# A change to a kernel

A Trainium2 kernel in raw Bass. Each change is traced through the code before it is run; then its result is given, and at the end why.

## The inputs

From the reference program:

~~~python
kernel_name = 'mk_conv_attn_hybrid_d2_conv_nchw256_r4_bcb2ce'
~~~

The reference program's inputs, by name, type and shape:

~~~text
x: float32 [16, 64, 16, 16]
L0_conv_w0: float32 [64, 64, 1, 1]
L0_conv_b0: float32 [64]
L0_conv_w1: float32 [128, 16, 3, 3]
L0_conv_b1: float32 [128]
L0_conv_w2: float32 [64, 32, 1, 1]
L0_conv_b2: float32 [64]
L0_conv_w3: float32 [128, 32, 1, 1]
L0_conv_b3: float32 [128]
L0_conv_weight: float32 [64, 64]
L1_attn_fc_w: float32 [64, 64]
L1_attn_fc_b: float32 [64]
L1_attn_score_w: float32 [64]
L1_ffn_Wr: float32 [64, 8]
L1_ffn_br: float32 [8]
L1_ffn_W1: float32 [8, 64, 64]
L1_ffn_b1: float32 [8, 64]
L1_ffn_g1: float32 [8, 64]
L1_ffn_be1: float32 [8, 64]
L1_ffn_m1: float32 [8, 64]
L1_ffn_v1: float32 [8, 64]
L1_ffn_W2: float32 [8, 64, 64]
L1_ffn_b2: float32 [8, 64]
L1_ffn_g2: float32 [8, 64]
L1_ffn_be2: float32 [8, 64]
L1_ffn_m2: float32 [8, 64]
L1_ffn_v2: float32 [8, 64]
L1_ffn_Wo: float32 [8, 64, 64]
L1_ffn_bo: float32 [8, 64]
~~~

## The kernel

This version passes the check below. Parts that the changes do not touch are left out, as marked.

~~~python
from contextlib import ExitStack
import concourse.bass as bass
from concourse import mybir
ALU = mybir.AluOpType
ACT = mybir.ActivationFunctionType
F32 = mybir.dt.float32
F32R = mybir.dt.float32r
AX_X, AX_XY = mybir.AxisListType.X, mybir.AxisListType.XY
P = 128
B, C, S = 16, 64, 16
PIX = S * S
HALF_PIX = PIX // 2
PAIRS = B // 2
NK = 2
PK = PAIRS // NK
# ... lines 16 to 20 left out
E, HID = 8, 64
EP = E // 2
Q = 2
STRIP = 32
NQ = 4
STRIPS = NQ
PQ = PAIRS // NQ
BQ = B // NQ
# ... lines 29 to 31 left out
COLS = dict(
    gn1=P, w0=P, b0=1, gn2=P, b1=2, ident=P, gn3=P, gna=C, w2=2 * C, b2=1, w3=4 * P, weight=2 * C,
    fc=P, fcb=1, score=2, wr=E, br=Q * E, ffn1=EP * P, ffn2=EP * P, ffo=EP * C,
    bn=5 * 3 * EP, swap=2 * P, ident2=C, centre=P,
)
ROW_COLS = dict(sel=Q * EP * P, bo=Q * P)
def columns(cols=COLS):
    at, out = 0, {}
    for name, n in cols.items():
        out[name] = (at, at + n)
# ... lines 42 to 60 stand in the diff
    row_where, n_rows = columns(ROW_COLS)
    n_early = where["b1"][1]
    x_pairs = x.rearrange("(b h) c y x -> b (h c) (y x)", h=2)
    out_pairs = out.rearrange("(b h) c y x -> b (h c) (y x)", h=2)
    with ExitStack() as ctx:
        def sb(name, shape, dt=F32):
            return ctx.enter_context(nc.sbuf_tensor(name, shape, dt))
        def sem(name):
            return ctx.enter_context(nc.semaphore(name))
        par = sb("par", [P, n_params])
        def w(name, rows=P):
            a, b = where[name]
            return par[0:rows, a:b]
        row_par = sb("row_par", [STRIPS * STRIP, n_rows])
        def r_(name, strip=0):
            a, b = row_where[name]
            return row_par[strip * STRIP:(strip + 1) * STRIP, a:b]
        xin = sb("xin", [P, PAIRS, PIX])
        xnorm = sb("xnorm", [P, PAIRS, PIX])
        act0 = sb("act0", [P, PAIRS, PIX])
        norm0 = sb("norm0", [P, PAIRS, PIX])
        pad = sb("pad", [P, PAIRS, PAD, PAD])
        y = sb("y", [P, B, PIX])
        x1 = sb("x1", [P, PAIRS, PIX])
# ... lines 85 to 90 stand in the diff
        def by_quarter(t):
            return t[:].rearrange("p (k i) n -> p k (i n)", k=NQ)
        hch = by_quarter(xnorm)
        qch = by_quarter(act0)
        xn2 = hn
        res = act0
# ... lines 97 to 100 left out
        held += twos(norm0, 4) + y_blocks[0:4]
        held += y_blocks[4:8] + twos(xin, 4)
        held += twos(xnorm, 4) + [square[:, k].rearrange("p q b c -> p (q b c)") for k in range(NQ)]
        w1 = sb("w1", [P, TAPS, C])
# ... lines 105 to 110 left out
        wb = sb("wb", [P, Q, EP, P])
        minus_half = sb("minus_half", [P, 32])
        warm = sb("warm", [P, 512], mybir.dt.bfloat16)
        small_names = {}
        def tile(name, rows, *dims):
# ... lines 116 to 118 left out
            if name not in small_names:
                small_names[name] = sb("s_" + name, [P, n])
# ... lines 121 to 123 left out
            if len(dims) == 3:
                return t.rearrange("p (a b c) -> p a b c", a=dims[0], b=dims[1])
            return t
        bank = [ctx.enter_context(nc.psum_tensor(f"bank{i}", [P, 512], F32)) for i in range(8)]
# ... lines 128 to 139 stand in the diff
            "early_params_loaded", "params_loaded", "conv1_w_loaded", "rows_loaded", "out_stored")
        x_loaded = [sem(f"x_loaded_{n}") for n in range(PAIRS // 2)]
        vector_done = sem("vector_done")
        small_ready = sem("small_ready")
        small_free = sem("small_free")
        var_ready = sem("var_ready")
        rstd_ready = sem("rstd_ready")
        stats_ready = sem("stats_ready")
        pads_zeroed, consts_ready, warm_ready, ones_ready = sem_list("pads_zeroed", "consts_ready", "warm_ready", "ones_ready")
        spread1_ready = sem("spread1_ready")
        scales_folded = sem("scales_folded")
        xnorm_ready, conv0_done, act0_ready = sem_list("xnorm_ready", "conv0_done", "act0_ready")
        pad_ready, conv1_done, y_ready = sem_list("pad_ready", "conv1_done", "y_ready")
        window_tanh_ready = sem("window_tanh_ready")
        y_squared = sem("y_squared")
        gn3_shift_ready, y_normalised, gated_y_ready = sem_list("gn3_shift_ready", "y_normalised", "gated_y_ready")
        outconv_done, gn4_shift_ready, x_scaled, x1_ready = sem_list("outconv_done", "gn4_shift_ready", "x_scaled", "x1_ready")
# ... lines 157 to 163 stand in the diff
        xs_ready = sem("xs_ready")
        logits_ready, wexp_ready, wt_ready = sem_list("logits_ready", "wexp_ready", "wt_ready")
        spread_done, wb_ready = sem_list("spread_done", "wb_ready")
        z1_done, h1_ready, h1_by_dve, z2_done = sem_list("z1_done", "h1_ready", "h1_by_dve", "z2_done")
        h2_ready = sem("h2_ready")
        weighed = sem("weighed")
        mlp_done, res_ready = sem_list("mlp_done", "res_ready")
        def positions(names, without=()):
            found = [s for s in ORDER if s[0] in names and s not in without]
            return {s: i + 1 for i, s in enumerate(found)}
        SMALL_AT = positions({"gn1", "gn2", "s1row", "s2row", "gn3", "w2", "gna", "w3", "gn4", "score", "logits", "wt", "wb"}, {("wb", 1)})
        given = positions({"gn1", "gn2", "gn3", "win", "gna", "wan", "gn4"})
# ... lines 176 to 182 stand in the diff
                at += 1
                VAR_AT[part, k] = at
                var_tiles[part, k] = (f"{part}v{k}", rows, cols)
        def rstd(name):
            n, rows, cols = var_tiles[name]
            return tile(n + "r", rows, cols)
        def pairs_of(k):
            return slice(k * PQ, (k + 1) * PQ)
        def by_pixel_half(t, k):
            return t[:, pairs_of(k), :].rearrange("p i (q n) -> p q i n", q=Q)
        def flat(bank_):
            return bank_[:].rearrange("p (q i n) -> p q i n", q=Q, i=PQ)
        def image(k, i):
            return bank[CHAIN[k]][:, i * PIX:(i + 1) * PIX]
        def tokens(k):
            return bank[CHAIN[k]][:].rearrange("p (b c) -> p b c", c=C)
        def merged(t, k):
            return t[:, k].rearrange("p q b c -> p (q b) c")
# ... lines 201 to 204 left out
        def context_at(k, q, t):
            return 2 * (k * BQ + t - 1) + q + 1
# ... lines 207 to 209 left out
        def _(sp):
            for n in range(PAIRS // 2):
                pairs = slice(2 * n, 2 * n + 2)
                sp.dma_start(xin[:, pairs, :], x_pairs[pairs].rearrange("b p n -> p b n")).then_inc(x_loaded[n], 16)
# ... lines 214 to 217 left out
            for k in range(NQ):
                sp.wait_ge(res_ready, k + 1)
                sp.dma_start(out_pairs[pairs_of(k)].rearrange("b p n -> p b n"), res[:, pairs_of(k), :]).then_inc(out_stored, 16)
            sp.wait_ge(out_stored, 16 * NQ)
        @block.gpsimd
        def _(pool):
            G = nc.gpsimd
            def power(name):
                n, rows, cols = var_tiles[name]
                pool.wait_ge(var_ready, VAR_AT[name])
                G.tensor_tensor(rstd(name), tile(n, rows, cols), minus_half[0:rows, 0:cols], ALU.pow).then_inc(rstd_ready, 1)
            G.memset(warm[:], 0.0).then_inc(warm_ready, 1)
            G.memset(minus_half[:], -0.5).then_inc(consts_ready, 1)
            G.memset(ones[:], 1.0).then_inc(ones_ready, 1)
            for k in range(NK):
                G.memset(pad[:, k * PK:(k + 1) * PK], 0.0).then_inc(pads_zeroed, 1)
            pool.wait_ge(consts_ready, 1)
            for name, k in ORDER:
                if name == "gn1f":
                    power(("gn1", k))
                elif name == "bn":
                    power(("bnv", k))
                elif name in ("gn2f", "gn3f", "gnaf", "gn4f"):
                    power((name[:-1], k))
                elif name in ("ln1", "ln2"):
                    power((name, k))
        @block.scalar
        def _(act):
# ... lines 246 to 256 stand in the diff
                A.activation(y[:, 2 * u:2 * u + 2, :], bank[CONV1[k][2 * j + h]][:].rearrange("p (b n) -> p b n", b=2),
                             ACT.Silu, bias=w("b1")[:, j:j + 1]).then_inc(y_ready, 1)
            def square_sums(u):
                act.wait_ge(y_ready, u + 1)
                k, s = u // 2, 2 * (u % 2)
                for i in range(2):
                    A.activation(more[:, u, i * PIX:(i + 1) * PIX], y[:, 2 * u + i, :], ACT.Square,
                                 accum_out=tile(f"wsum{k}", P, 2, BQ)[:, 1, s + i:s + i + 1]).then_inc(y_squared, 1)
            def window_tanh(k):
                act.wait_ge(small_free, SMALL_AT["w2", k])
                A.activation(tile(f"wth{k}", C, BQ * WIN), tile(f"wh{k}", C, BQ * WIN), ACT.Tanh).then_inc(window_tanh_ready, 1)
            def normalise_y(k):
                act.wait_ge(gn3_shift_ready, k + 1)
                r, nb = rstd(("gn3", k)), tile(f"gn3v{k}nb", P, BQ)
                for b in range(BQ):
                    img = y[:, k * BQ + b, :]
                    A.activation(img, img, ACT.Identity, bias=nb[:, b:b + 1], scale=r[:, b:b + 1]).then_inc(y_normalised, 1)
            def scale_residual(k):
                act.wait_ge(gn4_shift_ready, k + 1)
                r, nb = rstd(("gn4", k)), tile(f"gn4v{k}nb", P, PQ)
                for i in range(PQ):
                    A.activation(x1[:, k * PQ + i, :], image(k, i), ACT.Identity, bias=nb[:, i:i + 1],
                                 scale=r[:, i:i + 1]).then_inc(x_scaled, 1)
            def radix_tanh(k):
                act.wait_ge(small_ready, SMALL_AT["w3", k])
                A.activation(tile(f"wt{k}", P, BQ * WIN), bank[SMALL][:, 0:BQ * WIN], ACT.Tanh, scale=0.5).then_inc(small_free, 1)
# ... lines 283 to 288 stand in the diff
            def fc_tanh(n):
                act.wait_ge(fc_done, n + 1)
                A.activation(qch[:, n, :], bank[CHAIN[n]][:], ACT.Tanh, bias=w("fcb")).then_inc(qch_ready, 1)
            def attention_exps(k):
                act.wait_ge(exps_in, k + 1)
# ... lines 294 to 300 stand in the diff
            def spread_first_scales():
                act.wait_ge(scales_folded, 1)
                for v in range(2):
                    for e in range(EP):
                        A.activation(spread1[:, v, e, :], w("ident"), ACT.Copy,
                                     scale=tile("bns", P, 3 * EP)[:, v * EP + e:v * EP + e + 1]).then_inc(spread1_ready, 1)
            def relu1(m):
# ... lines 308 to 311 left out
                for h in range(2):
                    if (m, h) not in ON_DVE:
                        col = h * EP + e
                        A.activation(h1[(2 * m + h) % 4][:], bank[Z1[h]][:], ACT.Relu,
                                     bias=tile("bnb", P, 3 * EP)[:, col:col + 1]).then_inc(h1_ready, 1)
            def relu2(m):
                act.wait_ge(z2_done, m + 1)
                col = 2 * EP + units[2 * m][1]
                for h in range(2):
                    A.activation(held[2 * m + h], bank[Z2[h]][:], ACT.Relu,
                                 bias=tile("bnb", P, 3 * EP)[:, col:col + 1]).then_inc(h2_ready, 1)
            def route():
                act.wait_ge(logits_ready, 1)
                A.activation(tile("wexp", P, Q * E), tile("lg", P, Q * E), ACT.Exp).then_inc(wexp_ready, 1)
            def weights_copy(q):
# ... lines 327 to 333 stand in the diff
            act.wait_ge(early_params_loaded, 16)
            for name, k in ORDER:
                if name in stages:
                    stages[name](k)
                elif name == "logits":
                    route()
        @block.vector
        def _(dve):
# ... lines 342 to 347 left out
            def each(t, rows, n, width):
                return t.rearrange("p (b o) -> p b o", o=1).broadcast_to([rows, n, width])
            def group_finish(name, n, rows=P):
# ... lines 351 to 356 left out
                V.scalar_tensor_tensor(tile(t, rows, n), ms[:, 1, :], EPS, sq, ALU.add, ALU.subtract).then_inc(var_ready, 1)
            def group_shift(name, n, rows=P, signal=None, unit=1.0):
                t, _, _ = var_tiles[name]
                dve.wait_ge(rstd_ready, VAR_AT[name])
                ins = V.scalar_tensor_tensor(tile(t + "nb", rows, n), tile(t + "ms", rows, 2, n)[:, 0, :], -unit, rstd(name), ALU.mult, ALU.mult)
                if signal is None:
                    step(ins)
                else:
                    ins.then_inc(signal, 1)
                    dve.wait_ge(signal, name[1] + 1)
                return rstd(name), tile(t + "nb", rows, n)
            def channel_stats(name, source, n, arrived=None):
                t, _, _ = var_tiles[name]
                raw = tile(t + "raw", P, n, 6)
                for i in range(n):
                    if arrived is not None:
                        arrived(i)
                    ins = V.bn_stats(raw[:, i, :], source(i))
                step(ins)
                parts = raw.rearrange("p n (a t) -> p n a t", a=2)
                V.scalar_tensor_tensor(parts[:, :, :, 0], parts[:, :, :, 1], float(HALF_PIX), parts[:, :, :, 1],
                                       ALU.mult, ALU.mult).then_inc(stats_ready, 1)
            def moments_finish(name, n):
                t, _, _ = var_tiles[name]
                ms, sq = tile(t + "ms", P, 2, n), tile(t + "sq", P, n)
                sums = bank[SMALL][:, 0:6 * n].rearrange("p (n a t) -> p n a t", n=n, a=2)
                dve.wait_ge(small_ready, SMALL_AT[name])
                V.tensor_reduce(ms[:, 0, :], sums[:, :, :, 1], AX_X, ALU.add)
                V.tensor_reduce(ms[:, 1, :], sums[:, :, :, 0:3:2], AX_XY, ALU.add).then_inc(small_free, 1)
                dve.wait_ge(small_free, SMALL_AT[name])
                step(V.scalar_tensor_tensor(sq, ms[:, 0, :], float(HALF_PIX) ** 2, ms[:, 0, :], ALU.mult, ALU.mult))
# ... lines 388 to 408 stand in the diff
                dve.wait_ge(params_loaded, 16)
                bn = w("bn").rearrange("p (a e) -> p a e", a=5)
                V.tensor_scalar(tile("bnvv0", P, 3 * EP), bn[:, 4, :], BN_EPS, None, ALU.add).then_inc(var_ready, 1)
            def fold_weights():
                bn = w("bn").rearrange("p (a e) -> p a e", a=5)
                bns, bnb = tile("bns", P, 3 * EP), tile("bnb", P, 3 * EP)
                dve.wait_ge(rstd_ready, VAR_AT["bnv", 0])
                V.tensor_tensor(bns, bn[:, 1, :], rstd(("bnv", 0)), ALU.mult)
                step(V.tensor_tensor(bnb, bn[:, 0, :], bn[:, 3, :], ALU.subtract))
                diag = tile("diag", P, EP, C)
                for e in range(EP):
                    V.tensor_scalar(diag[:, e, :], w("ident2"), bns[:, 2 * EP + e:2 * EP + e + 1], None, ALU.mult)
                step(V.tensor_tensor(bnb, bnb, bns, ALU.mult))
                V.tensor_tensor(bnb, bnb, bn[:, 2, :], ALU.add).then_inc(scales_folded, 1)
                V.tensor_scalar(b2half[:], w("b2", C), 0.5, None, ALU.mult)
                w3 = w("w3", C + 1).rearrange("p (a s m) -> p a s m", a=2, s=2)
# ... lines 425 to 432 left out
            def scale_first_layer():
                dve.wait_ge(small_ready, SMALL_AT["s1row", 0])
                V.tensor_tensor(f1s[:].rearrange("p e m -> p (e m)"), w("ffn1"), bank[SMALL][:], ALU.mult).then_inc(small_free, 1)
            def scale_second_layer():
                dve.wait_ge(small_ready, SMALL_AT["s2row", 0])
                V.tensor_tensor(f2s[:].rearrange("p v e m -> p (v e m)"), w("ffn2"), bank[SMALL][:], ALU.mult).then_inc(small_free, 1)
# ... lines 439 to 444 left out
            def gn3_stats(k):
                dve.wait_ge(y_squared, BQ * (k + 1))
                sums = tile(f"wst{k}", P, BQ, WIN)
                V.tensor_reduce(tile(f"wsum{k}", P, 2, BQ)[:, 0, :], sums, AX_X, ALU.add).then_inc(stats_ready, 1)
# ... lines 449 to 452 left out
            def window_in(k):
                r, nb = group_shift(("gn3", k), BQ, signal=gn3_shift_ready)
# ... lines 455 to 457 left out
                V.tensor_tensor(a, a, each(nb, P, BQ, WIN), ALU.add).then_inc(stats_ready, 1)
            def window_half(k):
                dve.wait_ge(small_ready, SMALL_AT["w2", k])
                V.tensor_scalar(tile(f"wh{k}", C, BQ * WIN), bank[SMALL][0:C, 0:BQ * WIN], 0.5, b2half[:, 0:1],
                                ALU.mult, ALU.add).then_inc(small_free, 1)
            def window_norm_stats(k):
# ... lines 464 to 468 left out
                V.tensor_reduce(tile(f"wr{k}", C, 2 * BQ), wa.rearrange("p a (b n) -> p (a b) n", n=WIN), AX_X,
                                ALU.add).then_inc(stats_ready, 1)
            def window_normalise(k):
                r, nb = group_shift(("gna", k), BQ, C)
# ... lines 473 to 475 left out
                V.tensor_tensor(an, an, each(nb, C, BQ, WIN), ALU.add).then_inc(stats_ready, 1)
            def gate_y(k):
                g = tile(f"gate{k}", P, BQ * 2, S)
                dve.wait_ge(small_free, SMALL_AT["w3", k])
# ... lines 480 to 483 left out
                V.tensor_tensor(yk, yk, g.rearrange("p n (o x) -> p n o x", o=1).broadcast_to([P, BQ * 2, 8, S]),
                                ALU.mult).then_inc(gated_y_ready, 1)
            def gn4_stats(k):
                channel_stats(("gn4", k), lambda i: image(k, i), PQ, lambda i: dve.wait_ge(outconv_done, k + 1))
            def residual1(k):
                group_shift(("gn4", k), PQ, signal=gn4_shift_ready, unit=HALF_PIX)
                for i in range(PQ):
                    dve.wait_ge(x_scaled, PQ * k + i + 1)
                    V.tensor_tensor(x1[:, k * PQ + i, :], x1[:, k * PQ + i, :], xin[:, k * PQ + i, :], ALU.add).then_inc(x1_ready, 1)
            def layer_norm_stats(name, n):
                dve.wait_ge(square_ready if name == "ln1" else square2_ready, n + 1)
                sq = tile(f"{name}sq{n}", P, Q * BQ)
                step(V.tensor_reduce(sq, merged(square, n), AX_X, ALU.add))
# ... lines 497 to 503 stand in the diff
                e = bank[SMALL][:, 0:Q * BQ].rearrange("p (q b) -> p q b", q=Q)
                for q in range(Q):
                    ins = V.tensor_tensor_scan(runmax[:, q, t0 + 1:t1 + 1], tile("lowest", P, BQ), e[:, q], runmax[:, q, t0:t0 + 1], ALU.max, ALU.max)
# ... lines 507 to 510 left out
            def attend(k):
# ... lines 512 to 518 left out
                V.tensor_tensor(a_, ex[:, 0], runsum[:, :, t0:t1], ALU.mult)
                step(V.reciprocal(inv, runsum[:, :, t0 + 1:t1 + 1]))
                V.tensor_tensor(b_, ex[:, 1], inv, ALU.mult)
                step(V.tensor_tensor(a_, a_, inv, ALU.mult))
                step(V.tensor_tensor(merged(ctxs, k), merged(hn, k), each(tile(f"coefb{k}", P, Q * BQ), P, Q * BQ, C), ALU.mult))
            def scan_context(k):
                a_ = tile(f"coefa{k}", P, Q, BQ)
                for t in range(BQ):
                    if k == t == 0:
                        continue
                    for q in range(Q):
                        before = ctxs[:, k, q, t - 1] if t else ctxs[:, k - 1, q, BQ - 1]
                        if context_at(k, q, t - 1) > 0:
# ... lines 532 to 542 stand in the diff
                if k == 0:
                    V.tensor_tensor(total, xs[:, k, :, 0, :], xs[:, k, :, 1, :], ALU.add).then_inc(xsum_ready, 1)
                else:
                    dve.wait_ge(xsum_ready, k)
                    V.tensor_tensor(part, xs[:, k, :, 0, :], tile(f"xsum{k - 1}", P, Q, P), ALU.add).then_inc(pairs_added, 1)
                    dve.wait_ge(pairs_added, k)
                    V.tensor_tensor(total, part, xs[:, k, :, 1, :], ALU.add).then_inc(xsum_ready, 1)
            def relu1(m):
                if (m, 1) in ON_DVE:
# ... lines 552 to 555 left out
                    V.tensor_scalar(h1[(2 * m + 1) % 4][:], bank[Z1[1]][:], tile("bnb", P, 3 * EP)[:, col:col + 1], 0.0,
                                    ALU.add, ALU.max).then_inc(h1_by_dve, 1)
            def routing_weights():
                dve.wait_ge(small_ready, SMALL_AT["logits", 0])
                lg, mx = tile("lg", P, Q, E), tile("lmax", P, Q)
                V.scalar_tensor_tensor(lg, bank[SMALL][:, 0:Q * E].rearrange("p (q e) -> p q e", q=Q), 1.0 / B,
                                       w("br").rearrange("p (q e) -> p q e", q=Q), ALU.mult, ALU.add).then_inc(small_free, 1)
                dve.wait_ge(small_free, SMALL_AT["logits", 0])
                step(V.tensor_reduce(mx, lg, AX_X, ALU.max))
                V.tensor_tensor(lg, lg, each(mx, P, Q, E), ALU.subtract).then_inc(logits_ready, 1)
# ... lines 566 to 570 left out
                for s in range(STRIPS):
                    V.tensor_tensor(soft[:, s * STRIP:s * STRIP + Q * E].rearrange("p (q e) -> p q e", q=Q), ex,
                                    each(sm, P, Q, E), ALU.mult).then_inc(wt_ready, 1)
            def weights_turned():
                dve.wait_ge(small_ready, SMALL_AT["wt", 0])
                V.tensor_copy(tile("wT", P, P), bank[SMALL][:, 0:P]).then_inc(small_free, 1)
            def weigh(n):
                e = units[n][1]
                dve.wait_ge(wb_ready, Q)
                dve.wait_ge(h2_ready, n + 1)
                t = held[n].rearrange("p (q i n) -> p q i n", q=Q, i=PQ)
# ... lines 582 to 592 stand in the diff
                "w2": window_half, "gna": window_norm_stats, "gnaf": lambda k: group_finish(("gna", k), BQ, C),
                "wan": window_normalise, "gate": gate_y, "gn4": gn4_stats, "gn4f": lambda k: moments_finish(("gn4", k), PQ),
                "x1": residual1, "ln1": lambda n: layer_norm_stats("ln1", n), "hn": lambda k: layer_norm_scale("ln1", k, hn_ready),
# ... lines 596 to 602 stand in the diff
                    stages[name](k)
        @block.tensor
        def _(pe):
            T = nc.tensor
            def small(name):
                if SMALL_AT[name] > 1:
                    pe.wait_ge(small_free, SMALL_AT[name] - 1)
            def group_product(name, matrix, rhs, rows, n):
# ... lines 611 to 617 stand in the diff
                    T.matmul(bank[TURN][:], warm[:, 0:P], warm[:], start=True, stop=True)
            def keep_warm(n):
                if n == 0:
                    pe.wait_ge(y_ready, 8)
# ... lines 622 to 631 stand in the diff
                pe.wait_ge(spread1_ready, 2 * EP)
                for v in range(2):
                    ins = T.matmul(bank[SMALL][v * C:(v + 1) * C, :], ones[:], spread1[:, v].rearrange("p e m -> p (e m)"),
                                   start=True, stop=True)
                ins.then_inc(small_ready, 1)
            def second_scale_rows():
                small(("s2row", 0))
                pe.wait_ge(scales_folded, 1)
                n = EP * C
                for v in range(2):
                    ins = T.matmul(bank[SMALL][:, v * n:(v + 1) * n], w("swap")[:, v * P:(v + 1) * P], tile("diag", P, n), start=True, stop=True)
                ins.then_inc(small_ready, 1)
            wo = w("ffo").rearrange("p (e m) -> p e m", e=EP)
            def conv1(n):
                k, tap = n // TAPS, n % TAPS
                if tap == 0:
                    if k == 0:
                        pe.wait_ge(conv1_w_loaded, 16)
                        pe.wait_ge(act0_ready, 2)
                    pe.wait_ge(pad_ready, PK * (k + 1))
                dy, dx = tap // 3, tap % 3
                for j in range(2):
                    b = k * PK + 2 * j
                    for h in range(2):
                        if tap == 0 and k and (j or h):
                            pe.wait_ge(y_ready, 2 * j + h)
                        for half in range(2):
                            rows, at = slice(C * h + 32 * half, C * h + 32 * half + 32), C * ((half + j) % 2)
# ... lines 660 to 663 left out
            def out_product(k):
                pe.wait_ge(gated_y_ready, k + 1)
                if k == 0:
                    pe.wait_ge(act0_ready, 4)
# ... lines 668 to 674 left out
            def block_of(k, q, i):
                at = (q * PQ + i) * P
                return bank[CHAIN[k]][:, at:at + P]
            def x1_block(k, q, i):
                return x1[:, k * PQ + i, q * P:(q + 1) * P]
            def to_tokens(k):
                pe.wait_ge(x_scaled, PQ * (k + 1))
                for i in range(PQ):
                    pe.wait_ge(x1_ready, PQ * k + i + 1)
                    for q in range(Q):
                        ins = T.matmul(block_of(k, q, i), x1_block(k, q, i), w("centre"), start=True, stop=True)
                ins.then_inc(tok_in_psum, 1)
            def pair_of(t, k, q, i):
# ... lines 688 to 693 stand in the diff
                ins.then_inc(hch_in_psum, 1)
            def fc(k):
                pe.wait_ge(hch_ready, k + 1)
                T.matmul(bank[CHAIN[k]][:], w("fc"), hch[:, k, :], start=True, stop=True).then_inc(fc_done, 1)
            def score(k):
                small(("score", k))
                pe.wait_ge(qch_ready, k + 1)
                for q in range(Q):
                    for i in range(PQ):
                        at, of = q * BQ + 2 * i, (q * PQ + i) * P
# ... lines 704 to 736 stand in the diff
                for q in range(Q):
                    ins = T.matmul(bank[SMALL][:, q * E:(q + 1) * E], tile(f"xsum{NQ - 1}", P, Q, P)[:, q, :], w("wr"), start=True, stop=True)
                ins.then_inc(small_ready, 1)
            def weights_transposed():
                small(("wt", 0))
                pe.wait_ge(wt_ready, STRIPS)
# ... lines 743 to 749 stand in the diff
                        at = (q * EP + e) * P
                        turned = tile("wT", P, P)[q * STRIP:(q + 1) * STRIP]
                        ins = T.matmul(bank[WEIGHTS[q]][:, e * P:(e + 1) * P], r_("sel", q)[:, at:at + P], turned, start=True, stop=True)
# ... lines 753 to 760 left out
            def layer1(m):
# ... lines 762 to 768 left out
                pe.wait_ge(xs_ready, k + 1)
                for h in range(2):
                    own = slice(h * C, (h + 1) * C)
                    for j in range(2):
                        to = slice(j * C, (j + 1) * C)
                        ins = T.matmul(bank[Z1[h]][to, :], f1s[own, e, to], xs[own, k], start=True, stop=True)
                ins.then_inc(z1_done, 1)
            def layer2(m):
                e = units[2 * m][1]
                if m == 0:
                    pe.wait_ge(ctx_added, 1)
                else:
                    pe.wait_ge(h2_ready, 2 * m)
                for h in range(2):
                    wait_relu1(m, h)
                    for half in range(2):
                        rows, at = slice(half * C, (half + 1) * C), C * ((half + h) % 2)
                        ins = T.matmul(bank[Z2[h]][at:at + C, :], f2s[rows, h, e, :], h1[(2 * m + h) % 4][rows, :], start=True, stop=True)
                ins.then_inc(z2_done, 1)
            def layer3(m):
                k, e, h = units[m]
# ... lines 790 to 800 stand in the diff
                "xnorm": conv0, "gn2": lambda k: moments_product(("gn2", k), w("gn2")),
                "s1row": lambda k: first_scale_rows(), "s2row": lambda k: second_scale_rows(),
                "conv": conv1,
                "gn3": lambda k: group_product(("gn3", k), w("gn3"), tile(f"wsum{k}", P, 2 * BQ), P, 2 * BQ),
# ... lines 805 to 812 stand in the diff
            pe.wait_ge(warm_ready, 1)
            for name, k in ORDER:
                if (name, k) == ("gn1", 0):
# ... lines 816 to 818 left out
def lay_out(inp):
# ... lines 820 to 858 left out
    w2 = np.zeros((C, C), f)
# ... lines 860 to 864 left out
    w3 = np.zeros((C + 1, 2, 2, C), f)
# ... lines 866 to 869 left out
        w3[C, 0, r, c] = inp["L0_conv_b3"][o]
# ... lines 871 to 887 left out
    bn = [[pair_rows(inp[f"L1_ffn_{n}{i}"], v).reshape(EP, P) for n in names] for i, v in ((1, 0), (1, 1), (2, 0))]
# ... lines 889 to 895 left out
    bo = twice(np.concatenate([inp["L1_ffn_bo"]] * 2, axis=1))
# ... lines 897 to 913 left out
~~~

## The check

Each version is built for the chip and then run in the instruction-level simulator with its race detector on. The run must end, and the outputs must be finite and agree with the reference within bounds. A version can fail by a data race, a semaphore race, a deadlock, NaN or inf, wrong values, a read of memory that it has not written, or a refusal by the build. The simulator fills memory that was never written with NaN and refuses most reads of bytes that still belong to an earlier tile.

## Change 1, to the kernel above

~~~diff
--- before.py
+++ after.py
@@ -42,19 +42,20 @@
         at += n
     return out, at
 ORDER = [(s.split(".")[0], int(s.split(".")[1])) for s in """
-    warm.0 warm.1 warm.2 warm.3 silu0.0 silu0.1 warm.4 warm.5 gn1.0 warm.6 warm.7 spr.0 warm.8 gn1f.0 warm.9 warm.10 silu.0 gn1.1 xnorm.0
-    gn1f.1 warm.11 warm.12 warm.13 warm.14 gn2.0 silu.1 gn2f.0 warm.15 xnorm.1 conv.0 conv.1 norm0.0 conv.2 conv.3 bn.0 gn2.1 silu.2 bnf.0
-    gn2f.1 conv.4 conv.5 conv.6 norm0.1 ws.0 conv.7 conv.8 ws.1 s2row.0 ws.2 conv.9 conv.10 gn3.0 conv.11 conv.12 silu.3 gn3f.0 conv.13
-    ws.3 win.0 w2.0 ynorm.0 conv.14 gna.0 gn3.1 gnaf.0 conv.15 conv.16 w3.0 conv.17 gn3f.1 silu.4 wan.0 silu.5 win.1 gate.0 w2.1 silu.6
-    outp.0 ws.4 gna.1 ws.5 ynorm.1 gnaf.1 gn3.2 gn4.0 silu.7 gn3f.2 w3.1 gn4f.0 wan.1 win.2 x1.0 w2.2 gate.1 tok.0 gna.2 ws.6 outp.1
-    gnaf.2 ws.7 ln1.0 ynorm.2 heat.0 gn4.1 wan.2 w3.2 gn4f.1 gn3.3 hn.0 heat.1 x1.1 hch.0 gn3f.3 gate.2 tok.1 win.3 ln1.1 fc.0 w2.3 outp.2
-    gna.3 score.0 gn4.2 gnaf.3 hn.1 ynorm.3 coef.0 cen.0 w3.3 wan.3 gn4f.2 att.0 scan.0 x1.2 hch.1 gate.3 ln2.0 tok.2 ln1.2 fc.1 s1row.0
-    outp.3 cen.1 gn4.3 xn2.0 gn4f.3 hn.2 t2.0 xt.0 x1.3 score.1 hch.2 coef.1 l1.0 tok.3 d1.0 fc.2 att.1 scan.1 d1.1 ln1.3 xr.0 l1.1 l2.0
-    ln2.1 score.2 l1.2 coef.2 l2.1 cen.2 hn.3 hch.3 d1.2 att.2 xn2.1 l2.2 l1.3 scan.2 fc.3 xt.1 d1.3 xr.1 ln2.2 score.3 coef.3 l1.4 l2.3
-    cen.3 d1.4 att.3 scan.3 l1.5 l2.4 d1.5 xn2.2 ln2.3 d1.6 l1.6 l2.5 xn2.3 xt.2 l1.7 l2.6 xt.3 d1.7 xr.2 l1.8 l2.7 l1.9 d1.8 xr.3 d1.9
-    logits.0 l2.8 l1.10 t2.1 wt.0 l2.9 wb.0 wb.1 l1.11 l2.10 t2.2 t2.3 l1.12 l2.11 mix.0 mix.1 l1.13 l2.12 mix.2 mix.3 l1.14 l2.13 mix.4
-    mix.5 l1.15 l2.14 mix.6 mix.7 mix.8 mix.9 l2.15 mix.10 mix.11 mix.12 mix.13 mix.14 mix.15 mix.16 mix.17 mix.18 mix.19 mix.20 mix.21
-    mix.22 mix.23 finish.0 mix.24 mix.25 finish.1 mix.26 mix.27 mix.28 mix.29 mix.30 finish.2 mix.31 finish.3
+    warm.0 warm.1 warm.2 warm.3 silu0.0 silu0.1 silu0.2 silu0.3 warm.4 warm.5 gn1.0 gn1.1 warm.6 warm.7 spr.0 warm.8 gn1f.0 gn1f.1 warm.9
+    warm.10 silu.0 gn1.2 gn1.3 xnorm.0 xnorm.1 gn1f.2 gn1f.3 warm.11 warm.12 warm.13 warm.14 gn2.0 gn2.1 silu.1 gn2f.0 gn2f.1 warm.15
+    xnorm.2 xnorm.3 conv.0 conv.1 norm0.0 norm0.1 conv.2 conv.3 bn.0 gn2.2 gn2.3 silu.2 bnf.0 gn2f.2 gn2f.3 conv.4 conv.5 conv.6 norm0.2
+    norm0.3 ws.0 conv.7 conv.8 ws.1 s2row.0 ws.2 conv.9 conv.10 gn3.0 conv.11 conv.12 silu.3 gn3f.0 conv.13 ws.3 win.0 w2.0 ynorm.0
+    conv.14 gna.0 gn3.1 gnaf.0 conv.15 conv.16 w3.0 conv.17 gn3f.1 silu.4 wan.0 silu.5 win.1 gate.0 w2.1 silu.6 outp.0 ws.4 gna.1 ws.5
+    ynorm.1 gnaf.1 gn3.2 gn4.0 silu.7 gn3f.2 w3.1 gn4f.0 wan.1 win.2 x1.0 w2.2 gate.1 tok.0 gna.2 ws.6 outp.1 gnaf.2 ws.7 ln1.0 xc.0
+    ynorm.2 heat.0 gn4.1 wan.2 w3.2 gn4f.1 gn3.3 hn.0 heat.1 x1.1 hch.0 gn3f.3 gate.2 tok.1 win.3 ln1.1 xc.1 fc.0 w2.3 outp.2 gna.3
+    score.0 gn4.2 gnaf.3 hn.1 ynorm.3 coef.0 w3.3 wan.3 gn4f.2 att.0 scan.0 cen.0 x1.2 hch.1 gate.3 ln2.0 tok.2 ln1.2 xc.2 fc.1 s1row.0
+    outp.3 gn4.3 xn2.0 gn4f.3 hn.2 t2.0 xt.0 x1.3 score.1 hch.2 coef.1 l1.0 tok.3 d1.0 fc.2 att.1 scan.1 cen.1 d1.1 ln1.3 xc.3 xr.0 l1.1
+    l2.0 ln2.1 score.2 l1.2 coef.2 l2.1 hn.3 hch.3 d1.2 att.2 xn2.1 l2.2 l1.3 scan.2 cen.2 fc.3 xt.1 d1.3 xr.1 ln2.2 score.3 coef.3 l1.4
+    l2.3 d1.4 att.3 scan.3 cen.3 l1.5 l2.4 d1.5 xn2.2 ln2.3 d1.6 l1.6 l2.5 xn2.3 xt.2 l1.7 l2.6 xt.3 d1.7 xr.2 l1.8 l2.7 l1.9 d1.8 xr.3
+    d1.9 logits.0 l2.8 l1.10 t2.1 wt.0 l2.9 wb.0 wb.1 t2.3 l1.11 l2.10 t2.2 l1.12 l2.11 mix.0 mix.1 l1.13 l2.12 mix.2 mix.3 l1.14 l2.13
+    mix.4 mix.5 l1.15 l2.14 mix.6 mix.7 mix.8 mix.9 l2.15 mix.10 mix.11 mix.12 mix.13 mix.14 mix.15 mix.16 mix.17 mix.18 mix.19 mix.20
+    mix.21 mix.22 mix.23 finish.0 mix.24 mix.25 finish.1 mix.26 mix.27 mix.28 mix.29 mix.30 finish.2 mix.31 finish.3
 """.split()]
 def conv_attention_experts(nc: bass.Bass, x: bass.AP, params: bass.AP, row_params: bass.AP, conv1_w: bass.AP, out: bass.AP):
     where, n_params = columns()
@@ -85,6 +86,7 @@
         more = sb("more", [P, 8, 512])
         square = sb("square", [P, NQ, Q, BQ, C])
         hn = sb("hn", [P, NQ, Q, BQ, C])
+        xc = sb("xc", [P, NQ, Q, BQ, C])
         ctxs = sb("ctxs", [P, NQ, Q, BQ, C])
         xs = sb("xs", [P, NQ, Q, PQ, P])
         h1 = [sb(f"h1_{i}", [P, 512]) for i in range(4)]
@@ -128,12 +130,12 @@
         CONV0 = ((0, 1), (5, 6))
         CONV1 = ((2, 3, 0, 1), (7, 2, 3, 0))
         CHAIN = (5, 1, 7, 0)
-        CONTEXT = (6, 1, 7, 0)
+        CONTEXT = 6
         SMALL = 4
         TURN = 7
         Z1, Z2 = (2, 3), (5, 6)
-        WEIGHTS = (4, 1)
-        OUT = (0, 1, 4, 7)
+        WEIGHTS = (4, 0)
+        OUT = (4, 1, 7, 0)
         def sem_list(*names):
             return [sem(n) for n in names]
         (early_params_loaded, params_loaded, conv1_w_loaded, rows_loaded, out_stored) = sem_list(
@@ -157,7 +159,7 @@
         tok_in_psum, square_ready, hn_ready, ctx_ready = sem_list("tok_in_psum", "square_ready", "hn_ready", "ctx_ready")
         hch_in_psum, hch_ready, fc_done, qch_ready = sem_list("hch_in_psum", "hch_ready", "fc_done", "qch_ready")
         exps_in, exps_ready = sem_list("exps_in", "exps_ready")
-        centred2, square2_ready, xn2_ready = sem_list("centred2", "square2_ready", "xn2_ready")
+        centred_kept, centred2, square2_ready, xn2_ready = sem_list("centred_kept", "centred2", "square2_ready", "xn2_ready")
         ctx_turned, ctx_added = sem_list("ctx_turned", "ctx_added")
         xt_ready = sem("xt_ready")
         pairs_added, xsum_ready = sem_list("pairs_added", "xsum_ready")
@@ -176,7 +178,7 @@
         STATS_AT = {({"win": "w2", "wan": "w3"}.get(name, name), k): n for (name, k), n in given.items()}
         var_tiles, VAR_AT, at = {}, {}, 0
         for name, k in ORDER:
-            parts = {"gn1f": [("gn1", P, PK)], "gn2f": [("gn2", P, PK)], "gn3f": [("gn3", P, BQ)], "gnaf": [("gna", C, BQ)],
+            parts = {"gn1f": [("gn1", P, PQ)], "gn2f": [("gn2", P, PQ)], "gn3f": [("gn3", P, BQ)], "gnaf": [("gna", C, BQ)],
                      "gn4f": [("gn4", P, PQ)], "bn": [("bnv", P, 3 * EP)],
                      "ln1": [("ln1", P, Q * BQ)], "ln2": [("ln2", P, Q * BQ)]}.get(name, [])
             for part, rows, cols in parts:
@@ -246,11 +248,9 @@
             A = nc.scalar
             act.dma_start(par[:, 0:n_early], params[:, 0:n_early]).then_inc(early_params_loaded, 16)
             def silu0(k):
-                for j in range(2):
-                    act.wait_ge(conv0_done, 2 * k + j + 1)
-                    b = k * PK + 2 * j
-                    A.activation(act0[:, b:b + 2, :], bank[CONV0[k][j]][:].rearrange("p (b n) -> p b n", b=2),
-                                 ACT.Silu, bias=w("b0")).then_inc(act0_ready, 1)
+                act.wait_ge(conv0_done, k + 1)
+                A.activation(act0[:, pairs_of(k), :], bank[CONV0[k // 2][k % 2]][:].rearrange("p (b n) -> p b n", b=2),
+                             ACT.Silu, bias=w("b0")).then_inc(act0_ready, 1)
             def silu1(u):
                 act.wait_ge(conv1_done, u + 1)
                 k, j, h = u // 4, (u // 2) % 2, u % 2
@@ -283,6 +283,9 @@
             def squares(n):
                 act.wait_ge(tok_in_psum, n + 1)
                 A.activation(merged(square, n), tokens(n), ACT.Square).then_inc(square_ready, 1)
+            def keep_centred(k):
+                act.wait_ge(tok_in_psum, k + 1)
+                A.activation(merged(xc, k), tokens(k), ACT.Copy).then_inc(centred_kept, 1)
             def hch_copies(n):
                 act.wait_ge(hch_in_psum, n + 1)
                 A.activation(hch[:, n, :], bank[CHAIN[n]][:], ACT.Copy).then_inc(hch_ready, 1)
@@ -294,7 +297,7 @@
                 A.activation(tile(f"aexp{k}", P, 2 * Q * BQ), tile(f"aarg{k}", P, 2 * Q * BQ), ACT.Exp).then_inc(exps_ready, 1)
             def squares2(n):
                 act.wait_ge(centred2, n + 1)
-                A.activation(merged(square, n), tokens(n), ACT.Square).then_inc(square2_ready, 1)
+                A.activation(merged(square, n), merged(xc, n), ACT.Square).then_inc(square2_ready, 1)
             def x_copies(n):
                 act.wait_ge(xt_ready, n + 1)
                 A.activation(xs[:, n], flat(bank[CHAIN[n]]), ACT.Copy).then_inc(xs_ready, 1)
@@ -327,7 +330,7 @@
                 act.wait_ge(spread_done, 1)
                 A.activation(wb[:, q], bank[WEIGHTS[q]][:].rearrange("p (e n) -> p e n", e=EP), ACT.Copy).then_inc(wb_ready, 1)
             stages = {"silu0": silu0, "silu": silu1, "ws": square_sums, "w2": window_tanh, "ynorm": normalise_y,
-                      "x1": scale_residual, "w3": radix_tanh, "ln1": squares, "hch": hch_copies, "fc": fc_tanh, "coef": attention_exps, "ln2": squares2,
+                      "x1": scale_residual, "w3": radix_tanh, "ln1": squares, "xc": keep_centred, "hch": hch_copies, "fc": fc_tanh, "coef": attention_exps, "ln2": squares2,
                       "xt": x_copies, "spr": lambda k: spread_first_scales(), "l1": relu1, "l2": relu2, "wb": weights_copy}
             act.wait_ge(consts_ready, 1)
             A.activation(tile("unused", P, 1), minus_half[:, 0:1], ACT.Silu)
@@ -388,21 +391,19 @@
                 V.scalar_tensor_tensor(tile(t, P, n), ms[:, 1, :], EPS, sq, ALU.add, ALU.subtract).then_inc(var_ready, 1)
             runmax, runsum = tile("runmax", P, Q, B + 1), tile("runsum", P, Q, B + 1)
             def gn1_stats(k):
-                channel_stats(("gn1", k), lambda i: xin[:, k * PK + i, :], PK,
-                              lambda i: dve.wait_ge(x_loaded[(k * PK + i) // 2], 16))
+                channel_stats(("gn1", k), lambda i: xin[:, k * PQ + i, :], PQ, lambda i: dve.wait_ge(x_loaded[k], 16))
             def normalise_x(k):
-                r, nb = group_shift(("gn1", k), PK, unit=HALF_PIX)
-                for i in range(PK):
-                    V.tensor_scalar(xnorm[:, k * PK + i, :], xin[:, k * PK + i, :], r[:, i:i + 1], nb[:, i:i + 1],
+                r, nb = group_shift(("gn1", k), PQ, unit=HALF_PIX)
+                for i in range(PQ):
+                    V.tensor_scalar(xnorm[:, k * PQ + i, :], xin[:, k * PQ + i, :], r[:, i:i + 1], nb[:, i:i + 1],
                                     ALU.mult, ALU.add).then_inc(xnorm_ready, 1)
             def gn2_stats(k):
-                channel_stats(("gn2", k), lambda i: act0[:, k * PK + i, :], PK,
-                              lambda i: dve.wait_ge(act0_ready, 2 * k + i // 2 + 1))
+                channel_stats(("gn2", k), lambda i: act0[:, k * PQ + i, :], PQ, lambda i: dve.wait_ge(act0_ready, k + 1))
             def normalise_0(k):
-                r, nb = group_shift(("gn2", k), PK, unit=HALF_PIX)
-                dve.wait_ge(pads_zeroed, k + 1)
-                for i in range(PK):
-                    b = k * PK + i
+                r, nb = group_shift(("gn2", k), PQ, unit=HALF_PIX)
+                dve.wait_ge(pads_zeroed, k // 2 + 1)
+                for i in range(PQ):
+                    b = k * PQ + i
                     V.tensor_scalar(pad[:, b, 1:S + 1, 1:S + 1], act0[:, b, :].rearrange("p (y x) -> p y x", y=S),
                                     r[:, i:i + 1], nb[:, i:i + 1], ALU.mult, ALU.add).then_inc(pad_ready, 1)
             def batch_norm_variances():
@@ -497,7 +498,7 @@
                 V.tensor_scalar(tile(var_tiles[name, n][0], P, Q * BQ), sq, 1.0 / C, EPS, ALU.mult, ALU.add).then_inc(var_ready, 1)
             def layer_norm_scale(name, n, ready):
                 dve.wait_ge(rstd_ready, VAR_AT[name, n])
-                V.tensor_tensor(merged(hn, n), tokens(n), each(rstd((name, n)), P, Q * BQ, C), ALU.mult).then_inc(ready, 1)
+                V.tensor_tensor(merged(hn, n), tokens(n) if name == "ln1" else merged(xc, n), each(rstd((name, n)), P, Q * BQ, C), ALU.mult).then_inc(ready, 1)
             def attention_coefficients(k):
                 t0, t1 = k * BQ, (k + 1) * BQ
                 dve.wait_ge(small_ready, SMALL_AT["score", k])
@@ -532,11 +533,14 @@
                             dve.wait_ge(ctx_ready, context_at(k, q, t - 1))
                         V.scalar_tensor_tensor(ctxs[:, k, q, t], before, a_[:, q, t:t + 1], ctxs[:, k, q, t],
                                                ALU.mult, ALU.add).then_inc(ctx_ready, 1)
+            def add_to_centred(k):
+                dve.wait_ge(centred_kept, k + 1)
+                dve.wait_ge(ctx_ready, context_at(k, Q - 1, BQ - 1))
+                V.tensor_tensor(merged(xc, k), merged(xc, k), merged(ctxs, k), ALU.add).then_inc(centred2, 1)
             def add_context(k):
-                dve.wait_ge(ctx_turned, k + 1)
-                dve.wait_ge(centred2, k + 1)
+                dve.wait_ge(ctx_turned, 1)
                 t = by_pixel_half(x1, k)
-                V.tensor_tensor(t, t, flat(bank[CONTEXT[k]]), ALU.add).then_inc(ctx_added, 1)
+                V.tensor_tensor(t, t, flat(bank[CONTEXT]), ALU.add).then_inc(ctx_added, 1)
             def sum_pairs(k):
                 dve.wait_ge(xs_ready, k + 1)
                 total, part = tile(f"xsum{k}", P, Q, P), tile(f"xpart{k}", P, Q, P)
@@ -582,11 +586,12 @@
                 V.tensor_tensor(t, t, wb[:, :, e:e + 1, :].broadcast_to([P, Q, PQ, P]), ALU.mult).then_inc(weighed, 1)
             def finish(k):
                 dve.wait_ge(mlp_done, PER_OUT * (k + 1))
-                dve.wait_ge(ctx_added, k + 1)
+                if k == 0:
+                    dve.wait_ge(ctx_added, 1)
                 V.tensor_tensor(by_pixel_half(res, k), flat(bank[OUT[k]]), by_pixel_half(x1, k), ALU.add).then_inc(res_ready, 1)
             stages = {
-                "gn1": gn1_stats, "gn1f": lambda k: moments_finish(("gn1", k), PK), "xnorm": normalise_x,
-                "gn2": gn2_stats, "gn2f": lambda k: moments_finish(("gn2", k), PK), "norm0": normalise_0,
+                "gn1": gn1_stats, "gn1f": lambda k: moments_finish(("gn1", k), PQ), "xnorm": normalise_x,
+                "gn2": gn2_stats, "gn2f": lambda k: moments_finish(("gn2", k), PQ), "norm0": normalise_0,
                 "bn": lambda k: batch_norm_variances(), "bnf": lambda k: fold_weights(),
                 "s1row": lambda k: scale_first_layer(), "s2row": lambda k: scale_second_layer(),
                 "ws": window_stats, "gn3": gn3_stats, "gn3f": lambda k: group_finish(("gn3", k), BQ), "win": window_in,
@@ -596,7 +601,7 @@
                 "coef": attention_coefficients, "att": attend, "scan": scan_context, "ln2": lambda n: layer_norm_stats("ln2", n),
                 "xn2": lambda k: layer_norm_scale("ln2", k, xn2_ready),
                 "logits": lambda k: routing_weights(), "mix": weigh, "finish": finish,
-                "wt": lambda k: weights_turned(), "xr": sum_pairs, "t2": add_context, "d1": relu1,
+                "wt": lambda k: weights_turned(), "xr": sum_pairs, "t2": lambda k: add_context(k) if k == 0 else None, "cen": add_to_centred, "d1": relu1,
             }
             for name, k in ORDER:
                 if name in stages:
@@ -611,7 +616,7 @@
                 small(name)
                 pe.wait_ge(stats_ready, STATS_AT[name])
                 T.matmul(bank[SMALL][0:rows, 0:n], matrix, rhs, start=True, stop=True).then_inc(small_ready, 1)
-            def moments_product(name, matrix, n=PK):
+            def moments_product(name, matrix, n=PQ):
                 group_product(name, matrix, tile(var_tiles[name][0] + "raw", P, 6 * n), P, 6 * n)
             def warm_up(n):
                 for _ in range(WARM):
@@ -622,10 +627,8 @@
                 for _ in range(WARM):
                     T.matmul(bank[Z1[0]][:], warm[:, 0:P], warm[:], start=True, stop=True)
             def conv0(k):
-                for j in range(PK // 2):
-                    b = k * PK + 2 * j
-                    pe.wait_ge(xnorm_ready, b + 2)
-                    T.matmul(bank[CONV0[k][j]][:], w("w0"), xnorm[:, b:b + 2, :], start=True, stop=True).then_inc(conv0_done, 1)
+                pe.wait_ge(xnorm_ready, PQ * (k + 1))
+                T.matmul(bank[CONV0[k // 2][k % 2]][:], w("w0"), xnorm[:, pairs_of(k), :], start=True, stop=True).then_inc(conv0_done, 1)
             def first_scale_rows():
                 small(("s1row", 0))
                 pe.wait_ge(ones_ready, 1)
@@ -688,6 +691,7 @@
                 return t[:, k, q, 2 * i:2 * i + 2, :].rearrange("p b c -> p (b c)")
             def to_channels(k):
                 pe.wait_ge(hn_ready, k + 1)
+                pe.wait_ge(centred_kept, k + 1)
                 for q in range(Q):
                     for i in range(PQ):
                         ins = T.transpose(block_of(k, q, i), pair_of(hn, k, q, i), w("ident"))
@@ -704,33 +708,28 @@
                         ins = T.matmul(bank[SMALL][:, at:at + 2], qch[:, k, of:of + P], w("score"), start=True, stop=True)
                 ins.then_inc(small_ready, 1)
             def x_transposes(k):
+                pe.wait_ge(qch_ready, k + 1)
                 pe.wait_ge(xn2_ready, k + 1)
                 for q in range(Q):
                     for i in range(PQ):
                         ins = T.transpose(block_of(k, q, i), pair_of(xn2, k, q, i), w("ident"))
                 ins.then_inc(xt_ready, 1)
-            def centre_again(k):
-                pe.wait_ge(qch_ready, k + 1)
-                for q in range(Q):
-                    for i in range(PQ):
-                        T.matmul(block_of(k, q, i), x1_block(k, q, i), w("centre"), start=(q == i == 0), stop=False)
-            def add_context(k):
-                for i in range(PQ):
-                    for q in range(Q):
-                        pe.wait_ge(ctx_ready, context_at(k, q, 2 * i + 1))
-                        ins = T.matmul(block_of(k, q, i), w("ident"), pair_of(ctxs, k, q, i), start=False, stop=(i == PQ - 1 and q == Q - 1))
-                ins.then_inc(centred2, 1)
             def context_out(k):
                 if k == 0:
                     pe.wait_ge(act0_ready, 4)
                 else:
                     pe.wait_ge(xs_ready, k + 1)
+                if k == NQ - 1:
+                    pe.wait_ge(wb_ready, Q)
+                to = bank[CONTEXT if k == 0 else OUT[k]]
                 for i in range(PQ):
                     for q in range(Q):
                         at = (q * PQ + i) * P
                         pe.wait_ge(ctx_ready, context_at(k, q, 2 * i + 1))
-                        ins = T.transpose(bank[CONTEXT[k]][:, at:at + P], pair_of(ctxs, k, q, i), w("ident"))
-                ins.then_inc(ctx_turned, 1)
+                        ins = T.matmul(to[:, at:at + P], pair_of(ctxs, k, q, i), w("ident"), is_transpose=True,
+                                       start=(q == i == 0), stop=(k == 0 and q == Q - 1 and i == PQ - 1))
+                if k == 0:
+                    ins.then_inc(ctx_turned, 1)
             def logits():
                 small(("logits", 0))
                 pe.wait_ge(xsum_ready, NQ)
@@ -743,7 +742,7 @@
                 T.transpose(bank[SMALL][:, 0:P], tile("wsoft", P, P), w("ident")).then_inc(small_ready, 1)
             def weights_spread():
                 small(("wb", 0))
-                pe.wait_ge(ctx_added, 2)
+                pe.wait_ge(xs_ready, NQ)
                 pe.wait_ge(rows_loaded, 16 * STRIPS)
                 for e in range(EP):
                     for q in range(Q):
@@ -790,11 +789,10 @@
                 pe.wait_ge(weighed, m + 1)
                 if m == 0:
                     pe.wait_ge(wb_ready, Q)
-                    pe.wait_ge(ctx_added, NQ)
                     for q in range(Q):
                         for s in range(STRIPS):
                             turned = tile("wT", P, P)[s * STRIP:(s + 1) * STRIP].rearrange("p (o n) -> p o n", o=1).broadcast_to([STRIP, PQ, P])
-                            T.matmul(bank[OUT[s]][:, q * PIX:(q + 1) * PIX], r_("bo", s)[:, q * P:(q + 1) * P], turned, start=(q == 0), stop=False)
+                            T.matmul(bank[OUT[s]][:, q * PIX:(q + 1) * PIX], r_("bo", s)[:, q * P:(q + 1) * P], turned, start=(q == s == 0), stop=False)
                 T.matmul(bank[OUT[k]][h * C:(h + 1) * C, :], wo[:, e, :], held[m], start=False, stop=(e == EP - 1)).then_inc(mlp_done, 1)
             stages = {
                 "warm": warm_up, "heat": keep_warm, "gn1": lambda k: moments_product(("gn1", k), w("gn1")),
@@ -805,8 +803,8 @@
                 "w2": lambda k: group_product(("w2", k), w("w2")[:, k % 2 * C:(k % 2 + 1) * C], tile(f"win{k}", P, BQ * WIN), C, BQ * WIN),
                 "gna": lambda k: group_product(("gna", k), w("gna", C), tile(f"wr{k}", C, 2 * BQ), C, 2 * BQ),
                 "w3": lambda k: group_product(("w3", k), w3d[:, k % 2, :], tile(f"wan{k}", C + 1, BQ * WIN), P, BQ * WIN),
-                "outp": out_product, "gn4": lambda k: moments_product(("gn4", k), w("gn1"), PQ),
-                "tok": to_tokens, "hch": to_channels, "fc": fc, "score": score, "xt": x_transposes, "cen": centre_again, "ln2": add_context, "t2": context_out,
+                "outp": out_product, "gn4": lambda k: moments_product(("gn4", k), w("gn1")),
+                "tok": to_tokens, "hch": to_channels, "fc": fc, "score": score, "xt": x_transposes, "t2": context_out,
                 "logits": lambda k: logits(), "mix": layer3, "wt": lambda k: weights_transposed(), "wb": lambda q: weights_spread() if q == 0 else None,
                 "l1": layer1, "l2": layer2,
             }
~~~

### Trace

1. The diff, in order.
 - ORDER: gn1, gn2, silu0, xnorm and norm0 run in quarters; xc.k is new; cen.k moves after scan.k; t2.3 follows wb.1.
 - New SBUF tensor `xc`, 4·2·4·64 floats = 8 KiB per partition.
 - `CONTEXT = 6`, `WEIGHTS = (4, 0)`, `OUT = (4, 1, 7, 0)`; new semaphore `centred_kept`.
 - var tiles gn1 and gn2 become PQ = 2 wide.
 - ACT: silu0 per quarter, new `keep_centred`, squares2 reads `xc`.
 - DVE: quarter statistics and normalisation, xn2 from `xc`, `add_to_centred`, add_context only for k = 0, finish waits changed.
 - PE: conv0 per quarter, `to_channels` waits `centred_kept`, centre_again and add_context removed, `x_transposes` waits `qch_ready`, `context_out` writes OUT[k], weights_spread and layer3 waits and start flags changed.

2. Counts of the quarter split. `act0_ready` gets one increment for each of four silu0, still 4 in total. conv0(k) writes `CONV0[k // 2][k % 2]`, banks 0, 1, 5, 6, with 2·256 = 512 columns. conv1 at its first tap waits `act0_ready` 2, so banks 0 and 1 have been read. `pad_ready` gets 2 per norm0: conv k=0 waits 4 (norm0.0, norm0.1), k=1 waits 8. `pads_zeroed, k // 2 + 1` gives 1, 1, 2, 2, and the memsets cover pairs 0–3 and 4–7. `x_loaded[k]` covers pairs 2k and 2k+1, exactly what gn1_stats(k) reads. Every count agrees.

3. Can the SMALL bank rotation stop? SMALL_AT for gn1.0–3 is 1–4, for gn2.0–3 it is 5–8. PE at gn1.3 waits `small_free` 3, given by DVE gn1f.2. DVE gets there through gn1.2, gn1.3, xnorm.0, xnorm.1; these need loads and gn1f.0/1, and none needs conv0. After gn1.3 PE runs conv0.0 and conv0.1; ACT gives `act0_ready` 1 and 2; DVE gn2.0, gn2.1 proceed. PE gn2.1 waits `small_free` 5 from gn2f.0. PE gn2.3 waits 7 from gn2f.2; DVE before that needs `act0_ready` 4, from xnorm.2/3 on PE, which precede conv.0. ACT's spr.0 stands after silu0.3 and needs bnf.0, which follows gn2.3 on DVE. There is no cycle. VAR_AT and STATS_AT follow the same ORDER that DVE and Pool walk.

4. Who writes `xc` before its first read? `keep_centred` writes all 512 columns of quarter k after `tok_in_psum`. `add_to_centred` waits `centred_kept, k + 1` and context_at(k,1,3) = 8k+6. The scan gives 6 increments for k=0 (t=0 skipped) and 8 for each later k: 6, 14, 22, 30. So every scan write is in. It adds in place and gives `centred2`; squares2 waits it; xn2 reads `xc` after `rstd_ready`, which follows `square2_ready`. Each link is signalled.

5. Is bank CHAIN[k] overwritten while `keep_centred` still reads? The next writer is `to_channels`, which waits `hn_ready` and `centred_kept`. fc follows `hch_ready`, and x_transposes waits `qch_ready`, the tanh read of the same bank. The removed centre_again carried that wait; it has moved.

6. Do ACT's xc read and DVE's hn read of the same bank have an order? hn waits `rstd_ready`, which follows `square_ready` and not `centred_kept`. So two reads of one bank stand on two engines with no semaphore between. The Trainium skill's PSUM page says reads against reads collide too on silicon if simultaneous. Here xc.k follows ln1.k directly on the ACT queue, a strict FIFO, while DVE must first reduce 512 columns, compute the variance, wait for the Pool power and be signalled back. The accesses are separated in time, roughly a copy against a whole chain, and neither changes data. A small risk stays if the detector asks for an order between reads.

7. x1 and its readers. add_context(0) alters x1 for quarter 0 only, after `ctx_turned` 1. The dropped `centred2` wait protected centre_again's reads of x1; the remaining reader, to_tokens(0), precedes t2.0 on PE, where matmuls complete in program order. For k ≥ 1 x1 is never altered, and finish(k) adds it to a bank that holds the context. finish 0 keeps `ctx_added` 1. layer2 m=0 waits `ctx_added` 1 before bank 6 becomes Z2.

8. Bank occupancy late on.
 - t2.1: bank 1 = CHAIN[1], waits `xs_ready` 2.
 - t2.2: bank 7 = CHAIN[2], waits 3.
 - weights_spread: bank 4 after the wt copy through `small`, bank 0 after `xs_ready` 4, the last read of CHAIN[3].
 - t2.3: bank 0 after `wb_ready` 2; ACT's wb.0 and wb.1 need `spread_done` from PE's earlier wb.0 and l2.9, also earlier. ACT can advance.
 - mix.0: bank 4 after `wb_ready` 2.
No reader of banks 1, 7, 0 remains before finish.

9. Does accumulation onto the context hold? In context_out for k=1 the first trip i=0, q=0 has start, clearing the bank's bits on all 128 partitions. The other three trips have start False, on disjoint 128-column blocks with clear bits, so they overwrite. The PSUM page says an fp32 transpose does set its bits. The bias then uses `start=(q == s == 0)`: only bank 4, q=0 starts. For s = 1, 2, 3 both q add onto set bits: context plus bias. For bank 4, q=1 meets bits cleared by q=0's start and overwrites columns 256–511. Layer3 products add with start False. Sum: bias + experts + context for k ≥ 1, and bias + experts for k = 0, where x1 holds the context. Each context is counted once.

10. Column layout: at = (q·PQ + i)·P matches `flat`, "p (q i n)", and finish's `by_pixel_half`. The operands, ctxs pair and identity, follow the order of the former `T.transpose(out, in, identity)`, and the tensor engine page gives `out = in.T @ identity`. The Trainium skill does not say how the builder takes `is_transpose=True` on matmul with start False; a leftover risk.

11. Space: named tensors come to roughly 160 KiB with `xc`, plus small tiles, clear of the 208 KiB limit. Square buffers: squares2 rewrites `square` after `centred2`, behind DVE's stepped ln1 reduction.

12. Weighing. No wait is short, no bank is overwritten early and the sums are complete. The riskiest new access is the bias accumulating onto the transposed context in banks 1, 7 and 0; the start on q == i == 0 with none on s ≥ 1 closes it. The unordered pair of reads in step 6 is the main remaining doubt, with the transpose flag next. The forecast is a pass.

Verdict before the run: it passes the check (chance of passing: 76 in 100).

### Result

The version failed with a data race.

~~~text
PsumBankConflict: PSUM bank conflict (core 0): DVE READ(bank5) and the earlier Activation READ(bank5) both use PSUM bank 5, partitions 0-31, and nothing orders them: the earlier instruction is Activation instruction #55 and engine DVE is only synchronized with Activation instructions through #54.
Prior Instruction I-226 : ACT Activation wait:S[tok_in_psum]>=1 out=[dt.float32@xc_set:[[2048, 128], [1, 512]]] in=[dt.float32@bank5_set:[[512, 128], [1, 512]], 0, 1, 0] func=ActivationFunctionType.Copy  update:S[centred_kept]++1
Current Instruction I-786 : DVE TensorTensor wait:S[rstd_ready]>=17 out=[dt.float32@hn_set:[[2048, 128], [1, 512]]] in=[dt.float32@bank5_set:[[512, 128], [1, 512]], dt.float32@s_ln1v0r_set:[[8, 128], [1, 8], [0, 64]]] op=AluOpType.mult  update:S[hn_ready]++1
~~~

## Trying a fix

Step 6 found this pair: I-226 is `keep_centred(0)` and I-786 is `layer_norm_scale` for ln1, both reading bank 5. The wait `rstd_ready>=17` covers Activation only through #54, the squares; #55 signals `centred_kept`, which this fix has DVE also await for every quarter.

~~~diff
--- before.py
+++ after.py
@@ -499,4 +499,6 @@
             def layer_norm_scale(name, n, ready):
                 dve.wait_ge(rstd_ready, VAR_AT[name, n])
+                if name == "ln1":
+                    dve.wait_ge(centred_kept, n + 1)
                 V.tensor_tensor(merged(hn, n), tokens(n) if name == "ln1" else merged(xc, n), each(rstd((name, n)), P, Q * BQ, C), ALU.mult).then_inc(ready, 1)
             def attention_coefficients(k):
~~~

`centred_kept` reaches n + 1 when the copy of quarter n completes, so all four ln1 reads are ordered. The copy needs only `tok_in_psum` and earlier ACT work, and stands before hn in ORDER, so no cycle appears. No space or count changes. The main risk is a second fault hidden so far, such as the transpose with start False or accumulation onto the context in banks 1, 7 and 0. Chance of passing: 85 in 100.

The patched version passed the check.

The run confirms that the added wait on `centred_kept` closes the race; no other fault showed, and the patched version was not run on a chip. The patch cures the fault and keeps the whole change, giving up only the possible overlap of the `hn` read with the Copy. It is not the only place: with xc.k ahead of ln1.k in `ORDER`, the chain from `square_ready` would likely cover the Copy too.

## Why change 1 failed

The rule is on the PSUM page of the Trainium skill: two engines on one bank and quadrant need an order, reads included. Before the change ACT's last read of the bank ahead of `hn` was the `Square`, which the `rstd_ready` chain covers. On a chip the page reports `PSUM_COLLISION` for such reads, mostly with wrong data, if they overlap; whether these would overlap is not run.

The trace in hindsight. Step 6 found the exact pair: "two reads of one bank stand on two engines with no semaphore between". It then set it down as a small risk because "The accesses are separated in time", and step 12, though it called the pair "the main remaining doubt", still forecast a pass. Its "No wait is short" is false, and its "riskiest new access" was the bias on the context and not this read. Likely timing is not an order, and the check names its race detector. "neither changes data" was also beside the point, since colliding reads can themselves return wrong data.

Step 5 asked only about the next writer of the bank, not its other reader.

Step 10 left `is_transpose=True` with `start` False open. The patched version leaves those lines alone and passes, so the build and simulator accept them; a chip run was not made.

To carry over. When a change adds a read of a PSUM bank on one engine, list every other engine's access to that bank in the same 32-partition quadrants, reads included. Require for each a semaphore chain, in one direction or the other, that covers the new instruction itself and not merely its predecessor on the same queue.
